# A change to a kernel

A Trainium2 kernel in Tile for eight cores. Each change is traced through the code before it is run; then its result is given, and at the end why.

## The inputs

From the reference program:

~~~python
kernel_name = 'mk_recurrent_d1_jaxref_r8_b316b1'
~~~

The reference program's inputs, by name, type and shape, before any split over the cores:

~~~text
L0_attn_u: bfloat16 [4, 256, 256]
L0_attn_W_in: bfloat16 [1156, 256]
L0_attn_W_conv: bfloat16 [640, 1, 4]
L0_attn_b_conv: bfloat16 [640]
L0_attn_dt_bias: bfloat16 [4]
L0_attn_A_log: bfloat16 [4]
L0_attn_D: bfloat16 [4]
L0_attn_norm_w: bfloat16 [512]
L0_attn_W_out: bfloat16 [256, 512]
L0_ffn_wg: bfloat16 [256, 8]
L0_ffn_fc1_w: bfloat16 [8, 256, 1024]
L0_ffn_fc1_b: bfloat16 [8, 1024]
L0_ffn_fc2_w: bfloat16 [8, 1024, 256]
L0_ffn_fc2_b: bfloat16 [8, 256]
~~~

## The kernel

This version passes the check below. Parts that the changes do not touch are left out, as marked.

~~~python
import numpy as np
import ml_dtypes
import concourse.bass as bass
import concourse.tile as tile
from concourse import mybir
from concourse.libnrt import PhysicalAddress, get_dma_mask_from_physical, logical_to_physical_core_id
BF = mybir.dt.bfloat16
F32 = mybir.dt.float32
ACT = mybir.ActivationFunctionType
ALU = mybir.AluOpType
AX = mybir.AxisListType
ET = mybir.EngineType
GROUPS = [list(range(8))]
def input_shard_spec():
    e8 = ("core_a", "core_b", "hbm")
    return {
        "L0_ffn_fc1_w": (e8, None, None),
        "L0_ffn_fc1_b": (e8, None),
        "L0_ffn_fc2_w": (e8, None, None),
        "L0_ffn_fc2_b": (e8, None),
        "L0_attn_dt_bias": ("hbm",),
        "L0_attn_A_log": ("hbm",),
# ... lines 23 to 25 left out
    }
def route(arm, r):
    chip = arm.logical - arm.logical % 8
    here = logical_to_physical_core_id(arm.logical, arm.node_id_4, trn_type="TRN2")
    there = logical_to_physical_core_id(chip + r, arm.node_id_4, trn_type="TRN2")
    pa = PhysicalAddress.from_phys(there, node_id=arm.node_id_4)
    return dict(pid=pa.pnc, routing_id=pa.rid, dma_engine_mask=get_dma_mask_from_physical(here, there))
def lanes(arm, src, dst):
    chip = arm.logical - arm.logical % 8
    a, b = (logical_to_physical_core_id(chip + r, arm.node_id_4, trn_type="TRN2") for r in (src, dst))
    return get_dma_mask_from_physical(a, b).bit_count()
def kernel(tc, ins, outs):
    nc = tc.nc
    u = ins["L0_attn_u"][:].flatten_outer_dims()
    w_in, w_conv, b_conv = ins["L0_attn_W_in"], ins["L0_attn_W_conv"], ins["L0_attn_b_conv"]
    out = outs[0]
    pt_d = nc.inline_tensor(np.eye(8, dtype=np.float32), name="ptab")
    V, S, G, T = nc.vector, nc.scalar, nc.gpsimd, nc.tensor
    with tc.sbuf_pool(name="sb", bufs=1) as sb, tc.psum_pool(name="ps", bufs=1) as ps:
        def pst(tag, name, shape=(128, 512), dtype=F32):
            return ps.tile(list(shape), dtype, name=name, tag=tag, bufs={"t": 2, "l": 1, "g": 2, "m": 3}[tag])
        def sbt(name, shape, dtype=BF):
            return sb.tile(list(shape), dtype, name=name)
        x = sbt("x", [128, 8, 256])
        ptab = sbt("ptabt", [128, 8], F32)
        xo = sbt("xo", [128, 256])
        wg = sbt("wg", [128, 2, 8])
        winx = sbt("winx", [128, 3, 256])
        winz = sbt("winz", [128, 2, 256])
        wdt = sbt("wdt", [2, 256])
# ... lines 56 to 63 left out
        b1 = sbt("b1", [128, 8])
        b2 = sbt("b2", [128, 256])
        bcv = sbt("bcv", [1, 640])
        ident = sbt("ident", [128, 128])
# ... lines 68 to 82 left out
        bcx = sbt("bcx", [128, 384])
        xr = u.rearrange("(n p) d -> p n d", p=128)
        sy = nc.sync.dma_start
        ysend = [sbt(f"ysend{q}", [128, 8, 128]) for q in range(2)]
        yrecv = [sbt(f"yrecv{q}", [128, 8, 128]) for q in range(2)]
        ssend = sbt("ssend", [128, 260])
        srecv = sbt("srecv", [128, 260])
        full = sbt("full", [128, 8, 256])
        def bc128(ap):
            return ap[:].unsqueeze(0).to_broadcast([128, 2])
        G.memset(b2[:], 0.0)
        with tc.manual_schedule(engines={ET.SP}):
            sy(out=wg[:], in_=ins["L0_ffn_wg"][:, :].rearrange("(k p) e -> p k e", p=128))
            for q in (0, 2):
                sy(out=x[:, 2 * q:2 * q + 2, :], in_=xr[:, 2 * q:2 * q + 2, :])
            sy(out=winx[:, 2, :], in_=w_in[1024:1152, :])
            sy(out=wcv[:], in_=w_conv[:, 0, :].rearrange("(t p) k -> p t k", p=128))
            pid = nc.sync.partition_id()
            par = pid % 2
            sy(out=winx[:, 0:2, :], in_=w_in[bass.ds(par * 256 + 512, 256), :].rearrange("(t p) d -> p t d", p=128))
            sy(out=alog[:], in_=bc128(ins["L0_attn_A_log"]))
            sy(out=dtb[:], in_=bc128(ins["L0_attn_dt_bias"]))
            sy(out=fc1[:], in_=ins["L0_ffn_fc1_w"][0].rearrange("(k p) h -> p k h", p=128))
            sy(out=b1[:], in_=ins["L0_ffn_fc1_b"][0].rearrange("(p m) -> p m", m=8))
            sy(out=bcv[:], in_=b_conv[:].unsqueeze(0))
            sy(out=winz[:], in_=w_in[bass.ds(par * 256, 256), :].rearrange("(t p) d -> p t d", p=128))
            sy(out=nwr[:], in_=ins["L0_attn_norm_w"][:].rearrange("(c p) -> c p", p=128))
            sy(out=wout[:], in_=ins["L0_attn_W_out"][:, :].rearrange("(t p) c -> p t c", p=128))
            sy(out=b2[0:1, :], in_=ins["L0_ffn_fc2_b"][:, :])
            sy(out=fc2[:], in_=ins["L0_ffn_fc2_w"][0].rearrange("(p m) d -> p m d", m=8))
            sy(out=dpar[:], in_=bc128(ins["L0_attn_D"]))
            sy(out=xo[:], in_=u[bass.ds(pid * 128, 128), :])
        ENG = {ET.PE, ET.Activation, ET.DVE, ET.Pool}
        with tc.manual_schedule(engines=ENG):
            for q in (1, 3):
                S.dma_start(out=x[:, 2 * q:2 * q + 2, :], in_=xr[:, 2 * q:2 * q + 2, :])
            S.preload_act_table_set("natural_log_exp_and_others")
            apid = nc.scalar.partition_id()
            apar = apid % 2
            S.dma_start(out=ptab[:], in_=pt_d[bass.ds(apid, 1), :].to_broadcast([128, 8]))
            S.dma_start(out=wdt[:], in_=w_in[bass.ds(apar * 2 + 1152, 2), :])
            V.memset(zero[:], 0.0)
            V.memset(mean_w[:], 1.0 / 256.0)
            V.memset(ones[:], 1.0)
# ... lines 127 to 144 left out
            pp = ppid % 2
            def tri(out_, in_, step, cm, op, fill, n=128):
                G.affine_select(out=out_, in_=in_, pattern=[[step, n]], compare_op=op, fill=fill, base=0, channel_multiplier=cm)
            tri(ident[:], ones[:, 0:128], -1, 1, ALU.is_equal, 0.0)
            G.iota(iota[:], pattern=[[1, 256]], base=-256, channel_multiplier=0, allow_small_or_imprecise_dtypes=True)
            tri(ustr[:], ones[:, 0:128], 1, -1, ALU.is_gt, 0.0)
            tri(lstr[:], ones[:, 0:128], -1, 1, ALU.is_gt, 0.0)
            G.tensor_scalar(out=n256[:], in0=ident[:], scalar1=-256.0, scalar2=None, op0=ALU.mult)
            tri(uif[:], ones[:, 0:128], 1, -1, ALU.is_ge, 0.0)
            t2 = sbt("t2", [128, 2])
            G.tensor_tensor(out=t2[:], in0=ident[:, 0:2], in1=ident[:, 2:4], op=ALU.add)
            G.tensor_tensor(out=t2[:], in0=t2[:], in1=ident[:, 4:6], op=ALU.add)
            sel = sbt("sel", [128, 2, 128])
            G.tensor_copy(out=sel[:], in_=t2[:].unsqueeze(2).to_broadcast([128, 2, 128]))
            G.tensor_scalar(out=maskn[:, 0:128], in0=lstr[:], scalar1=-1e30, scalar2=None, op0=ALU.mult)
            G.tensor_scalar(out=maskn[:, 256:384], in0=lstr[:], scalar1=-1e30, scalar2=None, op0=ALU.mult)
            dz = pst("m", "dz")
            def dummy(n, w=512):
                for _ in range(n):
                    T.matmul(dz[:, 0:w], zero[:, 0:128], zero[:, 0:w], start=True, stop=True)
            dummy(2)
            st = sbt("st", [128, 8, 6], F32)
            xT = sbt("xT", [128, 2, 1024])
            lg_sb = sbt("lgs", [128, 8, 10], F32)
            def x_t(q, e):
                tp = pst("t" if q < 2 else "m", f"xtp{q}", (128, 2, 256), BF)
                for k in range(2):
                    for jj in range(2):
                        T.transpose(tp[:, k, jj * 128:(jj + 1) * 128], x[:, 2 * q + jj, k * 128:(k + 1) * 128], ident[:])
                if e is S:
                    S.copy(out=xT[:, :, q * 256:(q + 1) * 256], in_=tp[:])
                else:
                    V.tensor_copy(out=xT[:, :, q * 256:(q + 1) * 256], in_=tp[:])
            def stats(j):
                V.bn_stats(out=st[:, j, :], in_=x[:, j, :])
            wmp = pst("l", "wmp", (128, 8))
            for k in range(2):
                T.matmul(wmp[:], mean_w[:], wg[:, k, :], start=(k == 0), stop=(k == 1))
            r0 = sbt("r0", [128, 2, 8], F32)
            wgo = sbt("wgo", [128, 2, 3, 8], F32)
            V.tensor_tensor(out=r0[:], in0=wg[:], in1=wmp[:].unsqueeze(1).to_broadcast([128, 2, 8]), op=ALU.subtract)
            V.tensor_copy(out=wgs[:, :, 0, 0:8], in_=r0[:])
            V.tensor_tensor(out=r0[:], in0=r0[:], in1=wgs[:, :, 0, 0:8], op=ALU.subtract)
            V.tensor_copy(out=wgs[:, :, 1, 0:8], in_=r0[:])
            V.tensor_tensor(out=wgs[:, :, 2, 0:8], in0=r0[:], in1=wgs[:, :, 1, 0:8], op=ALU.subtract)
            x_t(0, S)
            stats(0)
            stats(1)
            x_t(1, S)
            x_t(2, V)
            V.tensor_tensor(out=wgo[:], in0=wgs[:, :, :, 0:8],
                            in1=ptab[:].unsqueeze(1).unsqueeze(1).to_broadcast([128, 2, 3, 8]), op=ALU.mult)
            x_t(3, S)
            with nc.allow_low_precision("one-hot sum is exact"):
                V.tensor_reduce(out=wgs[:, :, :, 8:9], in_=wgo[:], axis=AX.X, op=ALU.add)
            stats(2)
            stats(3)
            lg = pst("l", "lg", (128, 8, 30))
            def logits(q):
                for j in (2 * q, 2 * q + 1):
                    for k in range(2):
                        T.matmul(lg[:, j, :], xT[:, k, j * 128:(j + 1) * 128], wgs[:, k].rearrange("p t e -> p (t e)"),
                                 start=(k == 0), stop=(k == 1))
            winT = sbt("winT", [128, 2, 640])
            wdT = sbt("wdT", [128, 2, 2])
            wbp = pst("t", "wbp", (128, 2, 386), BF)
            for q in range(4):
                logits(q)
            for k in range(2):
                T.transpose(wbp[:, k, 384:386], wdt[:, k * 128:(k + 1) * 128], ident[0:2, 0:2])
                T.transpose(wbp[:, k, 256:384], winx[:, 2, k * 128:(k + 1) * 128], ident[:])
            dummy(3)
            wdm = pst("m", "wdm", (128, 2))
            ss = sbt("ss", [128, 4], F32)
            sj = sbt("sj", [128, 256])
            for j in range(4, 8):
                S.activation(out=sj[:], in_=x[:, j, :], func=ACT.Square, accum_out=ss[:, j - 4:j - 3])
            S.copy(out=wdT[:], in_=wbp[:, :, 384:386])
            wdr = sbt("wdr", [128, 2, 2], F32)
            wds = sbt("wds", [128, 2, 2, 2])
            wdmS = sbt("wdmS", [128, 2], F32)
            V.tensor_reduce(out=lg_sb[:], in_=lg[:].rearrange("p n (t e) -> p n e t", t=3), axis=AX.X, op=ALU.add)
            gt = sbt("gt", [128, 8, 8])
            V.tensor_tensor(out=gt[:], in0=lg_sb[:, :, 0:8], in1=lg_sb[:, :, 8:9].to_broadcast([128, 8, 8]), op=ALU.is_gt)
            smv = lg_sb[:, 4:8, 9:10]
            V.tensor_scalar(out=st[:, 4:8, 1:2], in0=smv, scalar1=1.0 / 256.0, scalar2=None, op0=ALU.mult)
            mu = sbt("mu", [128, 8, 1], F32)
            df = sbt("df", [128, 8, 1], F32)
# ... lines 233 to 253 left out
            G.tensor_tensor(out=wdr[:], in0=wdT[:], in1=wdmS[:].unsqueeze(1).to_broadcast([128, 2, 2]), op=ALU.subtract)
            G.tensor_copy(out=wds[:, :, 0, :], in_=wdr[:])
            G.tensor_tensor(out=wds[:, :, 1, :], in0=wdr[:], in1=wds[:, :, 0, :], op=ALU.subtract)
            V.tensor_tensor(out=df[:], in0=st[:, :, 1:2], in1=st[:, :, 4:5], op=ALU.subtract)
            V.tensor_tensor(out=m2[:, 0:4], in0=st[:, 0:4, 2:3], in1=st[:, 0:4, 5:6], op=ALU.add)
            V.tensor_tensor(out=m2[:, 4:8, 0], in0=sm2[:], in1=ss[:], op=ALU.add)
            V.scalar_tensor_tensor(out=df[:], in0=df[:], scalar=64.0, in1=df[:], op0=ALU.mult, op1=ALU.mult)
            V.tensor_tensor(out=mu[:], in0=st[:, :, 1:2], in1=st[:, :, 4:5], op=ALU.add)
            posc = sbt("posc", [128, 8], F32)
            V.tensor_reduce(out=posc[:], in_=pos[:].rearrange("p s n -> p n s"), axis=AX.X, op=ALU.min)
            V.tensor_tensor(out=m2[:], in0=m2[:], in1=df[:], op=ALU.add)
            for k in range(2):
                for t in range(2):
                    T.transpose(wbp[:, k, t * 128:(t + 1) * 128], winx[:, t, k * 128:(k + 1) * 128], ident[:])
            dt_p = pst("m", "dt_p", (128, 2, 4))
            for j in range(2):
                for k in range(2):
                    T.matmul(dt_p[:, j, :], xT[:, k, bass.ds(pb * 256 + j * 128, 128)], wds[:, k].rearrange("p t h -> p (t h)"),
                             start=(k == 0), stop=(k == 1))
            S.activation(out=lv[:], in_=m2[:, :, 0], func=ACT.Ln, scale=1.0 / 256.0, bias=epst[:])
            S.activation(out=rs[:], in_=lv[:], func=ACT.Exp, scale=-0.5)
            aug = sbt("aug", [128, 8, 6])
            S.copy(out=aug[:, :, 0], in_=rs[:])
            S.copy(out=winT[:, :, 256:640], in_=wbp[:, :, 0:384])
            wcx = sbt("wcx", [128, 3, 4])
            S.copy(out=wcx[:, 2, :], in_=wcv[:, 4, :])
            S.copy(out=wcx[:, 0:2, :], in_=wcv[:, bass.ds(apar * 2, 2), :])
            S.copy(out=bcx[0:1, 0:256], in_=bcv[:, bass.ds(apar * 256, 256)])
            S.copy(out=bcx[0:1, 256:384], in_=bcv[:, 512:640])
            aexp = sbt("aexp", [128, 2], F32)
            S.activation(out=aexp[:], in_=alog[:], func=ACT.Exp)
            P = sbt("P", [128, 8, 256])
            def onehot(e, j):
                e.tensor_scalar(out=P[:, j, :], in0=iota[:], scalar1=posc[:, j:j + 1], scalar2=None, op0=ALU.is_equal)
            dps = [pst("g", f"dp{i}", (128, 256)) for i in range(2)]
            PT = sbt("PT", [128, 2, 1024])
            ptp = [pst("t" if i == 0 else "m", f"ptp{i}", (128, 1024), BF) for i in range(2)]
            def p_t(j):
                for i in range(2):
                    T.transpose(ptp[i][:, j * 128:(j + 1) * 128], P[:, j, i * 128:(i + 1) * 128], ident[:])
            def disp(j):
                for i in range(2):
                    T.matmul(dps[i][:], P[:, j, i * 128:(i + 1) * 128], x[:, j, :], start=(j == 0), stop=(j == 7))
# ... lines 297 to 305 left out
            onehot(V, 3)
            V.tensor_tensor(out=aug[:, :, 1], in0=rs[:], in1=aug[:, :, 0], op=ALU.subtract)
            V.tensor_copy(out=aug[:, :, 2], in_=nmr[:])
            onehot(V, 4)
            V.tensor_tensor(out=aug[:, :, 3], in0=nmr[:], in1=aug[:, :, 2], op=ALU.subtract)
            onehot(V, 5)
            onehot(V, 6)
            V.tensor_reduce(out=m1[:], in_=lg_sb[:, :, 0:8], axis=AX.X, op=ALU.max)
            V.tensor_reduce(out=v22(dv0), in_=dt_p[:].rearrange("p j (t h) -> p j h t", t=2), axis=AX.X, op=ALU.add)
            V.tensor_tensor(out=qd[:], in0=lg_sb[:, :, 0:9], in1=m1[:].unsqueeze(2).to_broadcast([128, 8, 9]), op=ALU.subtract)
            V.tensor_tensor(out=v22(dv), in0=v22(dv0), in1=rs[:, bass.ds(vb * 2, 2)].unsqueeze(2).to_broadcast([128, 2, 2]), op=ALU.mult)
            V.tensor_tensor(out=qd[:], in0=qd[:], in1=rs[:].unsqueeze(2).to_broadcast([128, 8, 9]), op=ALU.mult)
            V.tensor_tensor(out=v22(dv), in0=v22(dv), in1=dtb[:].unsqueeze(1).to_broadcast([128, 2, 2]), op=ALU.add)
            V.scalar_tensor_tensor(out=da[:], in0=dv[:], scalar=-1.0, in1=dv[:], op0=ALU.mult, op1=ALU.min)
            for j in range(6):
                disp(j)
            sl_p = pst("l", "sl_p", (128, 2, 4))
            for i in range(2):
                for jj in range(8):
                    T.matmul(sl_p[:, i, :], P[:, jj, i * 128:(i + 1) * 128], aug[:, jj, 0:4], start=(jj == 0), stop=(jj == 7))
            disp(6)
            disp(7)
            sl = sbt("sl", [128, 4], F32)
            ex = sbt("ex", [128, 8, 9], F32)
            S.activation(out=de[:], in_=da[:], func=ACT.Exp)
            dn = sbt("dn", [128, 2, 256])
            V.tensor_scalar(out=du[:], in0=de[:], scalar1=1.0, scalar2=None, op0=ALU.add)
            V.tensor_reduce(out=sl[:], in_=sl_p[:].rearrange("p i (a t) -> p (i a) t", t=2), axis=AX.X, op=ALU.add)
            V.tensor_scalar(out=dn[:, 0, :], in0=dps[0][:], scalar1=sl[:, 0:1], scalar2=sl[:, 1:2], op0=ALU.mult, op1=ALU.add)
            S.activation(out=ex[:], in_=qd[:], func=ACT.Exp)
            S.activation(out=dl[:], in_=du[:], func=ACT.Ln)
            S.activation(out=dn[:, 1, :], in_=dps[1][:], func=ACT.Identity, scale=sl[:, 2:3], bias=sl[:, 3:4])
            S.preload_act_table_set("gelu_and_others")
            for j in range(5):
                p_t(j)
            dT = sbt("dT", [128, 2, 256])
            dtp = pst("t", "dtp", (128, 2, 256), BF)
            for i in range(2):
                for k in range(2):
                    T.transpose(dtp[:, k, i * 128:(i + 1) * 128], dn[:, i, k * 128:(k + 1) * 128], ident[:])
            xnm = sbt("xnm", [128, 2, 256])
            def own_norm(j):
                V.tensor_scalar(out=xnm[:, j, :], in0=x[:, bass.ds(vb * 2 + j, 1), :].rearrange("p a f -> p (a f)"),
                                scalar1=rs[:, bass.ds(vb * 2 + j, 1)], scalar2=nmr[:, bass.ds(vb * 2 + j, 1)],
                                op0=ALU.mult, op1=ALU.add)
            own_norm(0)
            V.tensor_copy(out=dT[:], in_=dtp[:])
            own_norm(1)
            b1f = sbt("b1f", [128, 8], F32)
            G.tensor_copy(out=b1f[:], in_=b1[:])
            diag = sbt("diag", [128, 12, 128])
            def mk_diag(t0, t1):
                n = (t1 - t0) * 4
                G.tensor_tensor(out=diag[:, t0 * 4:t1 * 4], in0=ident[:].unsqueeze(1).to_broadcast([128, n, 128]),
                                in1=wcx[:, t0:t1].rearrange("p t k -> p (t k)").unsqueeze(2).to_broadcast([128, n, 128]), op=ALU.mult)
            mk_diag(2, 3)
            mk_diag(0, 2)
            G.memset(full[:], 0.0)
            mtp = pst("m", "mtp", (128, 2, 2, 128), BF)
            zs = sbt("zs", [128, 2, 256])
            zt = sbt("zt", [128, 2, 256])
            wzp = pst("m", "wzp", (128, 2, 256), BF)
            xmT = sbt("xmT", [128, 2, 256])
            def mamba_t():
                for j in range(2):
                    for k in range(2):
                        T.transpose(mtp[:, k, j, :], xnm[:, j, k * 128:(k + 1) * 128], ident[:])
                for k in range(2):
                    for t in range(2):
                        T.transpose(wzp[:, k, t * 128:(t + 1) * 128], winz[:, t, k * 128:(k + 1) * 128], ident[:])
            def softplus():
                V.tensor_scalar(out=dd[:], in0=du[:], scalar1=-1.0, scalar2=1e-30, op0=ALU.add, op1=ALU.add)
                V.tensor_copy(out=PT[:, 0, :], in_=ptp[0][:])
                V.reciprocal(out=dr[:], in_=dd[:])
                V.tensor_copy(out=xmT[:], in_=mtp[:].rearrange("p k j l -> p k (j l)"))
                V.tensor_copy(out=PT[:, 1, :], in_=ptp[1][:])
                V.tensor_tensor(out=dr[:], in0=dr[:], in1=de[:], op=ALU.mult)
                V.tensor_copy(out=winT[:, :, 0:256], in_=wzp[:])
                V.scalar_tensor_tensor(out=dq[:], in0=dl[:], scalar=1e-30, in1=dr[:], op0=ALU.add, op1=ALU.mult)
                V.scalar_tensor_tensor(out=dt[:], in0=dv[:], scalar=0.0, in1=dq[:], op0=ALU.max, op1=ALU.add)
                V.scalar_tensor_tensor(out=adt[:], in0=v22(dt), scalar=-1.0,
                                       in1=aexp[:].unsqueeze(1).to_broadcast([128, 2, 2]), op0=ALU.mult, op1=ALU.mult)
            adt = sbt("adt", [128, 2, 2], F32)
            def proj(ts):
                xp = pst("m", f"xp{ts[0]}", (128, 2, 256))
                for i, t in enumerate(ts):
                    for k in range(2):
                        T.matmul(xp[:, i, :], winT[:, k, 256 + t * 128:384 + t * 128], xmT[:, k, :], start=(k == 0), stop=(k == 1))
                V.tensor_copy(out=xpre[:, ts[0]:ts[0] + len(ts), 4:260], in_=xp[:, 0:len(ts), :])
# ... lines 395 to 397 left out
            hT = sbt("hT", [128, 8, 256])
            def ffn1(mm):
                hp = pst("g", f"hp{mm}", (128, 2, 256))
                for i in range(2):
                    m = mm * 2 + i
                    for k in range(2):
                        T.matmul(hp[:, i, :], fc1[:, k, m:1024:8], dT[:, k, :], start=(k == 0), stop=(k == 1))
                for i in range(2):
                    m = mm * 2 + i
                    S.activation(out=hT[:, m, :], in_=hp[:, i, :], func=ACT.Gelu, bias=b1f[:, m:m + 1])
            ffn1(0)
            for j in range(5, 8):
                p_t(j)
            ffn1(1)
            mamba_t()
            softplus()
            ffn1(2)
            ffn1(3)
            proj((2,))
            proj((0, 1))
            ads = sbt("ads", [128, 2, 3, 2])
            ar = sbt("ar", [128, 2, 2], F32)
            G.tensor_copy(out=ads[:, :, 0, :], in_=adt[:])
            G.tensor_tensor(out=ar[:], in0=adt[:], in1=ads[:, :, 0, :], op=ALU.subtract)
            G.tensor_copy(out=ads[:, :, 1, :], in_=ar[:])
            G.tensor_tensor(out=ads[:, :, 2, :], in0=ar[:], in1=ads[:, :, 1, :], op=ALU.subtract)
            e8 = sbt("e8", [128, 8, 8], F32)
            for j in range(8):
                V.max(out=e8[:, j, :], in_=ex[:, j, 0:8])
            z8 = sbt("z8", [128, 8], F32)
            V.tensor_reduce(out=z8[:], in_=ex[:, :, 0:8], axis=AX.X, op=ALU.add)
            p1 = sbt("p1", [128, 8], F32)
            gs = sbt("gs", [128, 8], F32)
            ga = sbt("ga", [128, 8], F32)
            cown = sbt("cown", [128, 2, 2], F32)
            nwc = sbt("nwc", [128, 2], F32)
            zp = pst("m", "zp", (128, 2, 256))
            for t in range(2):
                for k in range(2):
                    T.matmul(zp[:, t, :], winT[:, k, t * 128:(t + 1) * 128], xmT[:, k, :], start=(k == 0), stop=(k == 1))
            nw_p = pst("t", "nw_p", (128, 2), BF)
            T.transpose(nw_p[:], nwr[:], ident[0:2, 0:2])
            wop = pst("t", "wop", (128, 2, 256), BF)
            for c in range(2):
                for t in range(2):
                    T.transpose(wop[:, c, t * 128:(t + 1) * 128], wout[:, t, c * 128:(c + 1) * 128], ident[:])
            cc_p = pst("l", "cc_p", (128, 2, 3, 2))
            av = lambda j: ads[:, j].rearrange("p t h -> p (t h)")
            T.matmul(cc_p[:, 0].rearrange("p t h -> p (t h)"), uif[:], av(0), start=True, stop=True)
            T.matmul(cc_p[:, 1].rearrange("p t h -> p (t h)"), uif[:], av(1), start=True, stop=False)
            T.matmul(cc_p[:, 1].rearrange("p t h -> p (t h)"), ones[:, 0:128], av(0), start=False, stop=True)
            V.reciprocal(out=p1[:], in_=z8[:])
            V.tensor_tensor(out=gs[:], in0=e8[:, :, 0], in1=e8[:, :, 1], op=ALU.add)
            V.tensor_scalar(out=nwc[:], in0=nw_p[:], scalar1=128.0 ** 0.5, scalar2=None, op0=ALU.mult)
            V.tensor_tensor(out=gs[:], in0=gs[:], in1=p1[:], op=ALU.mult)
            V.tensor_tensor(out=ga[:], in0=ex[:, :, 8], in1=p1[:], op=ALU.mult)
            V.tensor_reduce(out=cown[:], in_=cc_p[:].rearrange("p j t h -> p j h t"), axis=AX.X, op=ALU.add)
            V.tensor_scalar(out=gs[:], in0=gs[:], scalar1=1e-9, scalar2=None, op0=ALU.max)
            S.activation(out=zt[:], in_=zp[:], func=ACT.Tanh, scale=0.5)
            V.reciprocal(out=gs[:], in_=gs[:])
            V.scalar_tensor_tensor(out=zs[:], in0=zt[:], scalar=1.0, in1=zp[:], op0=ALU.add, op1=ALU.mult)
            V.tensor_tensor(out=ga[:], in0=ga[:], in1=gs[:], op=ALU.mult)
            csv = csb[:, :, 0:6].rearrange("p j (t h) -> p j t h", t=3)
            cr1 = sbt("cr1", [128, 2, 2], F32)
            bias = sbt("bias", [128, 2, 2], F32)
            G.tensor_copy(out=csv[:, :, 0, :], in_=cown[:])
            G.tensor_tensor(out=cr1[:], in0=cown[:], in1=csv[:, :, 0, :], op=ALU.subtract)
            G.tensor_copy(out=csv[:, :, 1, :], in_=cr1[:])
            G.tensor_tensor(out=csv[:, :, 2, :], in0=cr1[:], in1=csv[:, :, 1, :], op=ALU.subtract)
            G.tensor_scalar(out=bias[:], in0=cown[:], scalar1=-1.0, scalar2=None, op0=ALU.mult)
            dph = sbt("dph", [128, 2], F32)
            G.tensor_scalar(out=dph[:], in0=dpar[:], scalar1=0.5, scalar2=None, op0=ALU.mult)
            dI = sbt("dI", [128, 2, 128])
            G.tensor_tensor(out=dI[:], in0=ident[:].unsqueeze(1).to_broadcast([128, 2, 128]),
                            in1=dph[:].unsqueeze(2).to_broadcast([128, 2, 128]), op=ALU.mult)
            bcp = pst("m", "bcp", (128, 256))
            for k in range(4):
                T.matmul(bcp[:], diag[:, 8 + k, :], xpre[:, 2, 1 + k:257 + k], start=(k == 0), stop=False)
            T.matmul(bcp[:], bcx[:, 256:384], ones[:], start=False, stop=True)
            cp = pst("m", "cp", (128, 2, 256))
            for t in range(2):
                for k in range(4):
                    T.matmul(cp[:, t, :], diag[:, t * 4 + k, :], xpre[:, t, 1 + k:257 + k], start=(k == 0), stop=False)
                T.matmul(cp[:, t, :], bcx[:, t * 128:(t + 1) * 128], ones[:], start=False, stop=True)
            S.activation(out=th[:, 2, :], in_=bcp[:], func=ACT.Tanh, scale=0.5)
            V.tensor_copy(out=aug[:, :, 4], in_=ga[:])
            V.tensor_tensor(out=aug[:, :, 5], in0=ga[:], in1=aug[:, :, 4], op=ALU.subtract)
            for i in range(2):
                V.scalar_tensor_tensor(out=bc[:, i, :], in0=th[i * 64:(i + 1) * 64, 2, :], scalar=1.0, in1=bcp[i * 64:(i + 1) * 64, :],
                                       op0=ALU.add, op1=ALU.mult)
            woT = sbt("woT", [128, 2, 256])
            for c in range(2):
# ... lines 490 to 493 left out
            for i in range(2):
                for j in range(8):
                    T.matmul(gc_p[:, i, :], P[:, j, i * 128:(i + 1) * 128], aug[:, j, 4:6], start=(j == 0), stop=(j == 7))
            ct_p = pst("t", "ct_p", (128, 2, 128), BF)
            for j in range(2):
                T.transpose(ct_p[:, j, :], csb[:, j], ident[:])
# ... lines 500 to 504 left out
            eo = sbt("eo", [128, 2, 256])
            def ffn2(i):
                ep = pst("g", f"ep{i}", (128, 256))
                T.matmul(ep[:], ones[:, 0:128], b2[:], start=True, stop=False)
                for m in range(8):
                    T.matmul(ep[:], hT[:, m, i * 128:(i + 1) * 128], fc2[:, m, :], start=False, stop=(m == 7))
                if i == 0:
                    V.tensor_scalar(out=eo[:, i, :], in0=ep[:], scalar1=gc[:, i:i + 1], scalar2=None, op0=ALU.mult)
                else:
                    S.activation(out=eo[:, i, :], in_=ep[:], func=ACT.Copy, scale=gc[:, i:i + 1])
# ... lines 515 to 520 left out
            E = sbt("E", [128, 2, 384])
# ... lines 522 to 532 left out
            xtk = sbt("xtk", [128, 4, 128])
            V.tensor_tensor(out=xtk[:], in0=xkp[:], in1=dt[:].unsqueeze(2).to_broadcast([128, 4, 128]), op=ALU.mult)
            ffn2(1)
            MT = sbt("MT", [128, 2, 384])
# ... lines 537 to 539 left out
            for h in range(2):
                T.matmul(y_p[:, h, :], dI[:, h, :], xc[:, h, :], start=True, stop=False)
                T.matmul(y_p[:, h, :], xtk[:, h, :], MT[:, h, 0:256], start=False, stop=False)
                T.matmul(y_p[:, h, 128:256], xtk[:, 2 + h, :], MT[:, h, 256:384], start=False, stop=True)
            gT = sbt("gT", [128, 2, 256])
            V.tensor_tensor(out=gT[:], in0=y_p[:], in1=zs[:], op=ALU.mult)
            def scatter(q):
                ev = [(0, 4, "g", S), (4, 6, "g", S), (6, 8, "t", V)]
                for a, b, tag, e in ev:
                    yp = pst(tag, f"yp{q}{a}", (128, b - a, 128))
                    for j in range(a, b):
                        for c in range(2):
                            T.matmul(yp[:, j - a, :], PT[:, c, j * 128:(j + 1) * 128], eo[:, c, q * 128:(q + 1) * 128],
                                     start=(c == 0), stop=(c == 1))
                    if e is V:
                        V.tensor_copy(out=ysend[q][:, a:b, :], in_=yp[:])
                    else:
                        S.copy(out=ysend[q][:, a:b, :], in_=yp[:])
            gsq = sbt("gsq", [128, 2, 256])
            scatter(0)
            V.tensor_tensor(out=gsq[:], in0=gT[:], in1=gT[:], op=ALU.mult)
            so_p = pst("m", "so_p", (128, 256))
            mo_p = pst("t", "mo_p", (128, 1))
            for c in range(2):
                T.matmul(so_p[:], gT[:, c, bass.ds((1 - pp) * 128, 128)], woT[:, c, :], start=(c == 0), stop=(c == 1))
            S.copy(out=ssend[:, 0:256], in_=so_p[:])
            scatter(1)
            for c in range(2):
                T.matmul(mo_p[:], gsq[:, c, bass.ds((1 - pp) * 128, 128)], ones[:, 0:1], start=(c == 0), stop=(c == 1))
            V.memset(ssend[:, 258:260], 0.0)
            V.tensor_copy(out=ssend[:, 256:257], in_=mo_p[:])
            V.tensor_tensor(out=ssend[:, 257:258], in0=mo_p[:], in1=ssend[:, 256:257], op=ALU.subtract)
        with tc.collective(replica_groups=GROUPS, shared_outs=[yrecv[0][:], yrecv[1][:], srecv[:]], sems=4, stream="a") as cc:
            ya, yb, pair, done = cc.sems
            n = cc.remote_dma_broadcast_einops(yrecv[0][:], ysend[0][:], remote_sem=ya, rearrange="R p S f -> S p R f")
            for arm in tc.SwitchCoreId([ET.Pool]):
# ... lines 576 to 624 left out
~~~

## The check

Each version is built for the chip and then run in the instruction-level simulator with its race detector on. The run must end, and the outputs must be finite and agree with the reference within bounds. A version can fail by a data race, a semaphore race, a deadlock, NaN or inf, wrong values, a read of memory that it has not written, or a refusal by the build. The simulator fills memory that was never written with NaN and refuses most reads of bytes that still belong to an earlier tile. Tile gives a tile its slot at its first write; tiles of one tag take their slots in the order in which the code first writes them, while other ready work may be reordered; a deadlock over slots is found when the kernel is built. The race detector takes semaphore waits and drains, with what follows from them, as order. Queue order serves between TensorE's matmuls and transposes, except in the row-tile case below; on another engine it does not order a compute instruction's write after an earlier compute instruction's read, whatever the distance. It also counts as data races, when nothing orders them, two engines on one PSUM bank and 32-partition quadrant, reads included; two matmuls from different row tiles of one tiling mode into one bank and quadrant; and two Pool instructions in which different Q7 cores both read or both write the same 16 partitions, the cores being counted from each operand's start partition. A wait on an engine's compute instruction covers its earlier compute instructions. Most reads of SBUF or PSUM bytes last written under another tensor's name are refused, padding included.

## Change 1, to the kernel above

~~~diff
--- before.py
+++ after.py
@@ -92,13 +92,14 @@
             return ap[:].unsqueeze(0).to_broadcast([128, 2])
         G.memset(b2[:], 0.0)
         with tc.manual_schedule(engines={ET.SP}):
-            sy(out=wg[:], in_=ins["L0_ffn_wg"][:, :].rearrange("(k p) e -> p k e", p=128))
-            for q in (0, 2):
+            for q in range(4):
                 sy(out=x[:, 2 * q:2 * q + 2, :], in_=xr[:, 2 * q:2 * q + 2, :])
+            pid = nc.sync.partition_id()
+            sy(out=ptab[:], in_=pt_d[bass.ds(pid, 1), :].to_broadcast([128, 8]))
+            par = pid % 2
+            sy(out=wdt[:], in_=w_in[bass.ds(par * 2 + 1152, 2), :])
             sy(out=winx[:, 2, :], in_=w_in[1024:1152, :])
             sy(out=wcv[:], in_=w_conv[:, 0, :].rearrange("(t p) k -> p t k", p=128))
-            pid = nc.sync.partition_id()
-            par = pid % 2
             sy(out=winx[:, 0:2, :], in_=w_in[bass.ds(par * 256 + 512, 256), :].rearrange("(t p) d -> p t d", p=128))
             sy(out=alog[:], in_=bc128(ins["L0_attn_A_log"]))
             sy(out=dtb[:], in_=bc128(ins["L0_attn_dt_bias"]))
@@ -114,13 +115,10 @@
             sy(out=xo[:], in_=u[bass.ds(pid * 128, 128), :])
         ENG = {ET.PE, ET.Activation, ET.DVE, ET.Pool}
         with tc.manual_schedule(engines=ENG):
-            for q in (1, 3):
-                S.dma_start(out=x[:, 2 * q:2 * q + 2, :], in_=xr[:, 2 * q:2 * q + 2, :])
             S.preload_act_table_set("natural_log_exp_and_others")
+            S.dma_start(out=wg[:], in_=ins["L0_ffn_wg"][:, :].rearrange("(k p) e -> p k e", p=128))
             apid = nc.scalar.partition_id()
             apar = apid % 2
-            S.dma_start(out=ptab[:], in_=pt_d[bass.ds(apid, 1), :].to_broadcast([128, 8]))
-            S.dma_start(out=wdt[:], in_=w_in[bass.ds(apar * 2 + 1152, 2), :])
             V.memset(zero[:], 0.0)
             V.memset(mean_w[:], 1.0 / 256.0)
             V.memset(ones[:], 1.0)
@@ -158,6 +156,8 @@
             G.tensor_copy(out=sel[:], in_=t2[:].unsqueeze(2).to_broadcast([128, 2, 128]))
             G.tensor_scalar(out=maskn[:, 0:128], in0=lstr[:], scalar1=-1e30, scalar2=None, op0=ALU.mult)
             G.tensor_scalar(out=maskn[:, 256:384], in0=lstr[:], scalar1=-1e30, scalar2=None, op0=ALU.mult)
+            notme = sbt("notme", [128, 8], F32)
+            G.tensor_scalar(out=notme[:], in0=ptab[:], scalar1=-1.0, scalar2=1.0, op0=ALU.mult, op1=ALU.add)
             dz = pst("m", "dz")
             def dummy(n, w=512):
                 for _ in range(n):
@@ -177,19 +177,19 @@
                     V.tensor_copy(out=xT[:, :, q * 256:(q + 1) * 256], in_=tp[:])
             def stats(j):
                 V.bn_stats(out=st[:, j, :], in_=x[:, j, :])
+            x_t(0, S)
             wmp = pst("l", "wmp", (128, 8))
             for k in range(2):
                 T.matmul(wmp[:], mean_w[:], wg[:, k, :], start=(k == 0), stop=(k == 1))
             r0 = sbt("r0", [128, 2, 8], F32)
             wgo = sbt("wgo", [128, 2, 3, 8], F32)
+            stats(0)
+            stats(1)
             V.tensor_tensor(out=r0[:], in0=wg[:], in1=wmp[:].unsqueeze(1).to_broadcast([128, 2, 8]), op=ALU.subtract)
             V.tensor_copy(out=wgs[:, :, 0, 0:8], in_=r0[:])
             V.tensor_tensor(out=r0[:], in0=r0[:], in1=wgs[:, :, 0, 0:8], op=ALU.subtract)
             V.tensor_copy(out=wgs[:, :, 1, 0:8], in_=r0[:])
             V.tensor_tensor(out=wgs[:, :, 2, 0:8], in0=r0[:], in1=wgs[:, :, 1, 0:8], op=ALU.subtract)
-            x_t(0, S)
-            stats(0)
-            stats(1)
             x_t(1, S)
             x_t(2, V)
             V.tensor_tensor(out=wgo[:], in0=wgs[:, :, :, 0:8],
@@ -199,6 +199,7 @@
                 V.tensor_reduce(out=wgs[:, :, :, 8:9], in_=wgo[:], axis=AX.X, op=ALU.add)
             stats(2)
             stats(3)
+            dummy(1, 256)
             lg = pst("l", "lg", (128, 8, 30))
             def logits(q):
                 for j in (2 * q, 2 * q + 1):
@@ -213,7 +214,7 @@
             for k in range(2):
                 T.transpose(wbp[:, k, 384:386], wdt[:, k * 128:(k + 1) * 128], ident[0:2, 0:2])
                 T.transpose(wbp[:, k, 256:384], winx[:, 2, k * 128:(k + 1) * 128], ident[:])
-            dummy(3)
+            dummy(4)
             wdm = pst("m", "wdm", (128, 2))
             ss = sbt("ss", [128, 4], F32)
             sj = sbt("sj", [128, 256])
@@ -266,10 +267,6 @@
                 for t in range(2):
                     T.transpose(wbp[:, k, t * 128:(t + 1) * 128], winx[:, t, k * 128:(k + 1) * 128], ident[:])
             dt_p = pst("m", "dt_p", (128, 2, 4))
-            for j in range(2):
-                for k in range(2):
-                    T.matmul(dt_p[:, j, :], xT[:, k, bass.ds(pb * 256 + j * 128, 128)], wds[:, k].rearrange("p t h -> p (t h)"),
-                             start=(k == 0), stop=(k == 1))
             S.activation(out=lv[:], in_=m2[:, :, 0], func=ACT.Ln, scale=1.0 / 256.0, bias=epst[:])
             S.activation(out=rs[:], in_=lv[:], func=ACT.Exp, scale=-0.5)
             aug = sbt("aug", [128, 8, 6])
@@ -287,7 +284,6 @@
                 e.tensor_scalar(out=P[:, j, :], in0=iota[:], scalar1=posc[:, j:j + 1], scalar2=None, op0=ALU.is_equal)
             dps = [pst("g", f"dp{i}", (128, 256)) for i in range(2)]
             PT = sbt("PT", [128, 2, 1024])
-            ptp = [pst("t" if i == 0 else "m", f"ptp{i}", (128, 1024), BF) for i in range(2)]
             def p_t(j):
                 for i in range(2):
                     T.transpose(ptp[i][:, j * 128:(j + 1) * 128], P[:, j, i * 128:(i + 1) * 128], ident[:])
@@ -317,8 +313,14 @@
             V.tensor_tensor(out=qd[:], in0=qd[:], in1=rs[:].unsqueeze(2).to_broadcast([128, 8, 9]), op=ALU.mult)
             V.tensor_tensor(out=v22(dv), in0=v22(dv), in1=dtb[:].unsqueeze(1).to_broadcast([128, 2, 2]), op=ALU.add)
             V.scalar_tensor_tensor(out=da[:], in0=dv[:], scalar=-1.0, in1=dv[:], op0=ALU.mult, op1=ALU.min)
-            for j in range(6):
+            for j in range(4):
                 disp(j)
+            for j in range(2):
+                for k in range(2):
+                    T.matmul(dt_p[:, j, :], xT[:, k, bass.ds(pb * 256 + j * 128, 128)], wds[:, k].rearrange("p t h -> p (t h)"),
+                             start=(k == 0), stop=(k == 1))
+            disp(4)
+            disp(5)
             sl_p = pst("l", "sl_p", (128, 2, 4))
             for i in range(2):
                 for jj in range(8):
@@ -336,6 +338,7 @@
             S.activation(out=dl[:], in_=du[:], func=ACT.Ln)
             S.activation(out=dn[:, 1, :], in_=dps[1][:], func=ACT.Identity, scale=sl[:, 2:3], bias=sl[:, 3:4])
             S.preload_act_table_set("gelu_and_others")
+            ptp = [pst("t" if i == 0 else "l", f"ptp{i}", (128, 1024), BF) for i in range(2)]
             for j in range(5):
                 p_t(j)
             dT = sbt("dT", [128, 2, 256])
@@ -343,6 +346,21 @@
             for i in range(2):
                 for k in range(2):
                     T.transpose(dtp[:, k, i * 128:(i + 1) * 128], dn[:, i, k * 128:(k + 1) * 128], ident[:])
+            b1f = sbt("b1f", [128, 8], F32)
+            G.tensor_copy(out=b1f[:], in_=b1[:])
+            diag = sbt("diag", [128, 12, 128])
+            def mk_diag(t0, t1):
+                n = (t1 - t0) * 4
+                G.tensor_tensor(out=diag[:, t0 * 4:t1 * 4], in0=ident[:].unsqueeze(1).to_broadcast([128, n, 128]),
+                                in1=wcx[:, t0:t1].rearrange("p t k -> p (t k)").unsqueeze(2).to_broadcast([128, n, 128]), op=ALU.mult)
+            mk_diag(2, 3)
+            oth = sbt("oth", [128, 8, 8], F32)
+            om = sbt("om", [128, 8], F32)
+            z8 = sbt("z8", [128, 8], F32)
+            gs = sbt("gs", [128, 8], F32)
+            ga = sbt("ga", [128, 8], F32)
+            G.tensor_tensor(out=oth[:], in0=ex[:, :, 0:8], in1=notme[:].unsqueeze(1).to_broadcast([128, 8, 8]), op=ALU.mult)
+            mk_diag(0, 2)
             xnm = sbt("xnm", [128, 2, 256])
             def own_norm(j):
                 V.tensor_scalar(out=xnm[:, j, :], in0=x[:, bass.ds(vb * 2 + j, 1), :].rearrange("p a f -> p (a f)"),
@@ -351,15 +369,14 @@
             own_norm(0)
             V.tensor_copy(out=dT[:], in_=dtp[:])
             own_norm(1)
-            b1f = sbt("b1f", [128, 8], F32)
-            G.tensor_copy(out=b1f[:], in_=b1[:])
-            diag = sbt("diag", [128, 12, 128])
-            def mk_diag(t0, t1):
-                n = (t1 - t0) * 4
-                G.tensor_tensor(out=diag[:, t0 * 4:t1 * 4], in0=ident[:].unsqueeze(1).to_broadcast([128, n, 128]),
-                                in1=wcx[:, t0:t1].rearrange("p t k -> p (t k)").unsqueeze(2).to_broadcast([128, n, 128]), op=ALU.mult)
-            mk_diag(2, 3)
-            mk_diag(0, 2)
+            V.tensor_reduce(out=z8[:], in_=ex[:, :, 0:8], axis=AX.X, op=ALU.add)
+            V.tensor_reduce(out=om[:], in_=oth[:], axis=AX.X, op=ALU.max)
+            V.tensor_tensor(out=gs[:], in0=ex[:, :, 8], in1=om[:], op=ALU.add)
+            V.scalar_tensor_tensor(out=gs[:], in0=z8[:], scalar=1e-9, in1=gs[:], op0=ALU.mult, op1=ALU.max)
+            V.reciprocal(out=gs[:], in_=gs[:])
+            V.tensor_tensor(out=ga[:], in0=ex[:, :, 8], in1=gs[:], op=ALU.mult)
+            G.tensor_copy(out=aug[:, :, 4], in_=ga[:])
+            G.tensor_tensor(out=aug[:, :, 5], in0=ga[:], in1=aug[:, :, 4], op=ALU.subtract)
             G.memset(full[:], 0.0)
             mtp = pst("m", "mtp", (128, 2, 2, 128), BF)
             zs = sbt("zs", [128, 2, 256])
@@ -378,7 +395,6 @@
                 V.tensor_copy(out=PT[:, 0, :], in_=ptp[0][:])
                 V.reciprocal(out=dr[:], in_=dd[:])
                 V.tensor_copy(out=xmT[:], in_=mtp[:].rearrange("p k j l -> p k (j l)"))
-                V.tensor_copy(out=PT[:, 1, :], in_=ptp[1][:])
                 V.tensor_tensor(out=dr[:], in0=dr[:], in1=de[:], op=ALU.mult)
                 V.tensor_copy(out=winT[:, :, 0:256], in_=wzp[:])
                 V.scalar_tensor_tensor(out=dq[:], in0=dl[:], scalar=1e-30, in1=dr[:], op0=ALU.add, op1=ALU.mult)
@@ -411,6 +427,7 @@
             ffn1(1)
             mamba_t()
             softplus()
+            S.copy(out=PT[:, 1, :], in_=ptp[1][:])
             ffn1(2)
             ffn1(3)
             proj((2,))
@@ -421,14 +438,6 @@
             G.tensor_tensor(out=ar[:], in0=adt[:], in1=ads[:, :, 0, :], op=ALU.subtract)
             G.tensor_copy(out=ads[:, :, 1, :], in_=ar[:])
             G.tensor_tensor(out=ads[:, :, 2, :], in0=ar[:], in1=ads[:, :, 1, :], op=ALU.subtract)
-            e8 = sbt("e8", [128, 8, 8], F32)
-            for j in range(8):
-                V.max(out=e8[:, j, :], in_=ex[:, j, 0:8])
-            z8 = sbt("z8", [128, 8], F32)
-            V.tensor_reduce(out=z8[:], in_=ex[:, :, 0:8], axis=AX.X, op=ALU.add)
-            p1 = sbt("p1", [128, 8], F32)
-            gs = sbt("gs", [128, 8], F32)
-            ga = sbt("ga", [128, 8], F32)
             cown = sbt("cown", [128, 2, 2], F32)
             nwc = sbt("nwc", [128, 2], F32)
             zp = pst("m", "zp", (128, 2, 256))
@@ -446,17 +455,10 @@
             T.matmul(cc_p[:, 0].rearrange("p t h -> p (t h)"), uif[:], av(0), start=True, stop=True)
             T.matmul(cc_p[:, 1].rearrange("p t h -> p (t h)"), uif[:], av(1), start=True, stop=False)
             T.matmul(cc_p[:, 1].rearrange("p t h -> p (t h)"), ones[:, 0:128], av(0), start=False, stop=True)
-            V.reciprocal(out=p1[:], in_=z8[:])
-            V.tensor_tensor(out=gs[:], in0=e8[:, :, 0], in1=e8[:, :, 1], op=ALU.add)
             V.tensor_scalar(out=nwc[:], in0=nw_p[:], scalar1=128.0 ** 0.5, scalar2=None, op0=ALU.mult)
-            V.tensor_tensor(out=gs[:], in0=gs[:], in1=p1[:], op=ALU.mult)
-            V.tensor_tensor(out=ga[:], in0=ex[:, :, 8], in1=p1[:], op=ALU.mult)
             V.tensor_reduce(out=cown[:], in_=cc_p[:].rearrange("p j t h -> p j h t"), axis=AX.X, op=ALU.add)
-            V.tensor_scalar(out=gs[:], in0=gs[:], scalar1=1e-9, scalar2=None, op0=ALU.max)
             S.activation(out=zt[:], in_=zp[:], func=ACT.Tanh, scale=0.5)
-            V.reciprocal(out=gs[:], in_=gs[:])
             V.scalar_tensor_tensor(out=zs[:], in0=zt[:], scalar=1.0, in1=zp[:], op0=ALU.add, op1=ALU.mult)
-            V.tensor_tensor(out=ga[:], in0=ga[:], in1=gs[:], op=ALU.mult)
             csv = csb[:, :, 0:6].rearrange("p j (t h) -> p j t h", t=3)
             cr1 = sbt("cr1", [128, 2, 2], F32)
             bias = sbt("bias", [128, 2, 2], F32)
@@ -480,8 +482,6 @@
                     T.matmul(cp[:, t, :], diag[:, t * 4 + k, :], xpre[:, t, 1 + k:257 + k], start=(k == 0), stop=False)
                 T.matmul(cp[:, t, :], bcx[:, t * 128:(t + 1) * 128], ones[:], start=False, stop=True)
             S.activation(out=th[:, 2, :], in_=bcp[:], func=ACT.Tanh, scale=0.5)
-            V.tensor_copy(out=aug[:, :, 4], in_=ga[:])
-            V.tensor_tensor(out=aug[:, :, 5], in0=ga[:], in1=aug[:, :, 4], op=ALU.subtract)
             for i in range(2):
                 V.scalar_tensor_tensor(out=bc[:, i, :], in0=th[i * 64:(i + 1) * 64, 2, :], scalar=1.0, in1=bcp[i * 64:(i + 1) * 64, :],
                                        op0=ALU.add, op1=ALU.mult)
@@ -543,6 +543,10 @@
                 T.matmul(y_p[:, h, 128:256], xtk[:, 2 + h, :], MT[:, h, 256:384], start=False, stop=True)
             gT = sbt("gT", [128, 2, 256])
             V.tensor_tensor(out=gT[:], in0=y_p[:], in1=zs[:], op=ALU.mult)
+            gsq = sbt("gsq", [128, 2, 256])
+            so_p = pst("m", "so_p", (128, 256))
+            mo_p = pst("t", "mo_p", (128, 1))
+            V.tensor_tensor(out=gsq[:], in0=gT[:], in1=gT[:], op=ALU.mult)
             def scatter(q):
                 ev = [(0, 4, "g", S), (4, 6, "g", S), (6, 8, "t", V)]
                 for a, b, tag, e in ev:
@@ -555,20 +559,16 @@
                         V.tensor_copy(out=ysend[q][:, a:b, :], in_=yp[:])
                     else:
                         S.copy(out=ysend[q][:, a:b, :], in_=yp[:])
-            gsq = sbt("gsq", [128, 2, 256])
             scatter(0)
-            V.tensor_tensor(out=gsq[:], in0=gT[:], in1=gT[:], op=ALU.mult)
-            so_p = pst("m", "so_p", (128, 256))
-            mo_p = pst("t", "mo_p", (128, 1))
             for c in range(2):
                 T.matmul(so_p[:], gT[:, c, bass.ds((1 - pp) * 128, 128)], woT[:, c, :], start=(c == 0), stop=(c == 1))
             S.copy(out=ssend[:, 0:256], in_=so_p[:])
-            scatter(1)
             for c in range(2):
                 T.matmul(mo_p[:], gsq[:, c, bass.ds((1 - pp) * 128, 128)], ones[:, 0:1], start=(c == 0), stop=(c == 1))
             V.memset(ssend[:, 258:260], 0.0)
             V.tensor_copy(out=ssend[:, 256:257], in_=mo_p[:])
             V.tensor_tensor(out=ssend[:, 257:258], in0=mo_p[:], in1=ssend[:, 256:257], op=ALU.subtract)
+            scatter(1)
         with tc.collective(replica_groups=GROUPS, shared_outs=[yrecv[0][:], yrecv[1][:], srecv[:]], sems=4, stream="a") as cc:
             ya, yb, pair, done = cc.sems
             n = cc.remote_dma_broadcast_einops(yrecv[0][:], ysend[0][:], remote_sem=ya, rearrange="R p S f -> S p R f")
~~~

### Trace

1. The diff, in order.
 - SP block: the `wg` load leaves; all four `x` chunks are loaded on SP; `ptab` and `wdt` are loaded there with `pid` and `par`, now computed earlier.
 - ScalarE head: the two `x` loads and the `ptab` and `wdt` loads go; the `wg` load arrives.
 - GpSimd: new `notme` [128, 8] F32 from `ptab`.
 - `x_t(0, S)`, `stats(0)` and `stats(1)` move ahead of the `r0` chain; `dummy(1, 256)` is added and `dummy(3)` becomes `dummy(4)`, all on `dz` (tag "m").
 - The four matmuls into `dt_p` (tag "m") move from just after the `pst` call to between `disp(3)` and `disp(4)`.
 - `ptp` is created later, and `ptp[1]` changes from tag "m" to tag "l".
 - `b1f`, `diag` and `mk_diag` move up; `oth`, `om`, `z8`, `gs`, `ga` form a new gate calculation, and `aug[:, :, 4]` and `aug[:, :, 5]` are written by GpSimd.
 - `PT[:, 1, :]` is evacuated by ScalarE after `softplus()`.
 - The old `e8`, `p1` gate lines are removed.
 - `gsq`, `so_p`, `mo_p` are declared earlier; `scatter(1)` moves behind the `mo_p` work.

2. Loads. Is every moved load still traced before its first reader? `sy(out=ptab[:], ...)` and `sy(out=wdt[:], ...)` stand in the SP block, which precedes the ENG block. `pid = nc.sync.partition_id()` stands above its first use, and `par = pid % 2` above the `wdt` load. `S.dma_start(out=wg[:], ...)` precedes `T.matmul(wmp[:], mean_w[:], wg[:, k, :], ...)`. `apar` remains for `wcx` and `bcx`. No element is lost: `for q in range(4)` covers x indices 0:2, 2:4, 4:6 and 6:8.

3. `notme`. Operands are SBUF, on GpSimd, with `ptab` written by the SP load. The value is 1 - ptab, hence 0 for the own expert and 1 elsewhere. Legal and initialised.

4. Front reordering. Tag "t" first writes: `xtp0`, `xtp1`, `wbp`. Tag "l": `wmp`, then `lg`. `lg` takes the single "l" slot once the `r0` subtraction has read `wmp`; that VectorE line depends on `wg` and the `wmp` matmuls only, with `stats(0)` and `stats(1)` ahead of it depending on x. `dummy(1, 256)` writes `dz[:, 0:256]` with `start=True, stop=True`; `dz` is already allocated and nothing printed reads it. No cycle there.

5. The `dt_p` matmuls. The tile is created by `dt_p = pst("m", "dt_p", (128, 2, 4))`, which at the call gives it no slot. Who writes it? In the old text, the loop directly below the call: j=0,k=0 with start, j=0,k=1 with stop, then j=1 the same. In the new text these four matmuls come after `for j in range(4): disp(j)`.
 Who reads it? `V.tensor_reduce(out=v22(dv0), in_=dt_p[:].rearrange("p j (t h) -> p j h t", t=2), axis=AX.X, op=ALU.add)`. Is that line moved too? The diff has no hunk over it. The hunk that moves the matmuls in begins at the context line `V.tensor_tensor(out=qd[:], in0=qd[:], in1=rs[:]...`, which stands three lines below the reduce.

6. The new order written out, from `onehot(V, 6)`: reduce of `m1`; reduce of `dt_p` into `dv0`; `qd` subtract; `dv` multiply; `qd` multiply; `dv` add `dtb`; `da`; `disp(0)` to `disp(3)`; the four `dt_p` matmuls; `disp(4)`, `disp(5)`. So the reader is traced before every writer. Could the left-out lines 297 to 305 or 233 to 253 hold another write of `dt_p`? The first group precedes the reduce and is untouched by the diff; the old program had its full computation in the removed loop, and a write in 233 to 253 would precede the tile's creation. An extra write in 297 to 305 would have overwritten or doubled the value there, so none is expected.

7. Could dependency tracking repair the order? Dependencies come from the access history at the moment an instruction is traced. When the reduce is traced, `dt_p` has no writer, so no read-after-write edge and no wait on TensorE are made. The later matmuls instead gain a write-after-read edge on the reduce. By that edge the reduce executes before the matmuls on every run.

8. What the reduce sees. Tag "m" has 3 buffers with first writes `dz`, `xtp2`, `xtp3`, `wdm`, then `dt_p`. At the reduce, no matmul has given `dt_p` its data. Any bank it is resolved to holds an earlier tile (a transposed x tile, `wdm` or the dummy result), or bytes not written under the name `dt_p`. The check refuses such a read. If the slot is only obtained at the matmul while the matmul must follow the reduce, the builder could instead report a cycle; the printed text does not settle that, and the read before the write is the direct fault.

9. `ptp[1]` in tag "l". Sequence: `sl_p`, `ptp1`, `cc_p`. `p_t(0)` needs the slot after the `sl` reduce on VectorE, which needs only the `sl_p` matmuls issued earlier. `cc_p` needs `S.copy(out=PT[:, 1, :], in_=ptp[1][:])`, which follows `ffn1(1)` on ScalarE and needs `p_t(7)`, issued before `ffn1(1)`. `cc_p` matmuls come after `ffn1(3)`. That chain is acyclic. Size: 1024 BF elements are 2048 bytes, one bank.

10. New gate arithmetic. Old: ga = (ex8/z8) / max((e0+e1)/z8, 1e-9), that is ex8 / max(e0+e1, 1e-9·z8). New: ex8 / max(ex8+om, 1e-9·z8), where `om` is the largest other expert. If the own expert is in the top two, ex8+om equals e0+e1. If it is not, the token is not selected by the printed `is_gt` gate path (its fill-in lines are left out). Values agree for used tokens. `ex` is written by ScalarE before `oth` reads it; all operands are SBUF.

11. `aug` columns 4 and 5 are written by GpSimd from `ga`, read later by `gc_p` matmuls; the second instruction reads column 4 on the same partitions, hence the same core. `gsq`, `so_p`, `mo_p` move declarations only; `so_p` is written after `scatter(0)`, `mo_p` after its "t" tile, `ysend[1]` still before the collective.

12. Weighing. Steps 2 to 4 and 9 to 11 show no fault. Step 6 does, on every schedule: `dt_p` is read by VectorE before the code writes it. The forecast is a refused read of unwritten or foreign PSUM bytes; a build-time cycle or refusal is the less likely form.

Verdict before the run: it reads memory that it has not written, or goes out of bounds (chance of passing: 4 in 100).

### Result

The version read memory that it had not written, or went out of bounds.

~~~text
concourse.bass_interp.WorkerFailure: Worker process crashed during simulation: 1 (exit code 1), 2 (exit code 1), 3 (exit code 1), 4 (exit code 1), 5 (exit code 1), 6 (exit code 1), 7 (exit code 1), 8 (exit code 1)
Worker 1 raised RuntimeError: Attempt to read data for psum tensor dt_p_337 (id: 11) accessed memory that's potentially conflicting with
- xtp3_248 (line 46, id: 6)
(The other workers' errors are in this exception's `raised`, and on stderr.)
~~~

## Trying a fix

Step 6 found this fault and step 8 its form. In the message, `dt_p_337` is the tile read by the `dv0` reduce, and `xtp3_248` is the tag "m" tile whose bytes still lie there. The repair must trace the four matmuls before that reduce, still behind `disp(3)`.

~~~diff
--- before.py
+++ after.py
@@ -308,4 +308,10 @@
             onehot(V, 6)
             V.tensor_reduce(out=m1[:], in_=lg_sb[:, :, 0:8], axis=AX.X, op=ALU.max)
+            for j in range(4):
+                disp(j)
+            for j in range(2):
+                for k in range(2):
+                    T.matmul(dt_p[:, j, :], xT[:, k, bass.ds(pb * 256 + j * 128, 128)], wds[:, k].rearrange("p t h -> p (t h)"),
+                             start=(k == 0), stop=(k == 1))
             V.tensor_reduce(out=v22(dv0), in_=dt_p[:].rearrange("p j (t h) -> p j h t", t=2), axis=AX.X, op=ALU.add)
             V.tensor_tensor(out=qd[:], in0=lg_sb[:, :, 0:9], in1=m1[:].unsqueeze(2).to_broadcast([128, 8, 9]), op=ALU.subtract)
@@ -314,10 +320,4 @@
             V.tensor_tensor(out=v22(dv), in0=v22(dv), in1=dtb[:].unsqueeze(1).to_broadcast([128, 2, 2]), op=ALU.add)
             V.scalar_tensor_tensor(out=da[:], in0=dv[:], scalar=-1.0, in1=dv[:], op0=ALU.mult, op1=ALU.min)
-            for j in range(4):
-                disp(j)
-            for j in range(2):
-                for k in range(2):
-                    T.matmul(dt_p[:, j, :], xT[:, k, bass.ds(pb * 256 + j * 128, 128)], wds[:, k].rearrange("p t h -> p (t h)"),
-                             start=(k == 0), stop=(k == 1))
             disp(4)
             disp(5)
~~~

The reduce now follows all four writes of `dt_p` and waits for TensorE. TensorE keeps the changed order: `disp(0)` to `disp(3)`, the `dt_p` matmuls, `disp(4)`. No one-hot write is printed between the old and new places, so `P` is ready, and nothing before the reduce needs its result. Tag "m" gains no tile. The remaining risk is a fault further on that the early stop hid, perhaps in the new gate or in `ptp[1]` under tag "l"; steps 9 to 11 found none. Chance of passing: 88 in 100.

The patched version passed the check.

The pass confirms that the matmuls ahead of the reduce close the fault; the patched version was not run on a chip. The patch cures it and keeps `disp(3)`, `dt_p`, `disp(4)` on TensorE. The cause's "must trace the four matmuls before that reduce, still behind `disp(3)`" overstates the second half: ahead of `disp(0)` they would serve too, giving up that part of the change. Moving the reduce and its dependents below the matmuls is another place to mend.

## Why change 1 failed

The deciding rule is the check's: most reads of bytes that still belong to an earlier tile are refused, a VectorE reduce's among them. Before the change, the matmuls stood directly below `dt_p = pst("m", "dt_p", (128, 2, 4))`, ahead of the reduce. A chip would be harmed too, though this was not run: `dv0` would be formed from stale PSUM data, and the step sizes that follow from it would be wrong.

The trace in hindsight. Steps 5 and 6 decided it: the reader was not moved with its four writers.

Two steps are false. Step 9 says the `sl` reduce "needs only the `sl_p` matmuls issued earlier". `V.tensor_scalar(out=du[:], in0=de[:], ...)` stands ahead of it on VectorE and waits for ScalarE's `de`, so the reduce waits for that as well. The chain stays acyclic. Step 11 says that `gsq`, `so_p`, `mo_p` "move declarations only", but the instruction `V.tensor_tensor(out=gsq[:], in0=gT[:], in1=gT[:], op=ALU.mult)` moves too, from behind `scatter(0)` to ahead of it. That is harmless, since it still follows the write of `gT` and precedes the `mo_p` matmuls that read `gsq`.

The result settles step 8's doubt: the program was built and simulated, so no build-time cycle came first. It also bears out step 8's list, which had transposed x tiles among the possible earlier ones. Step 6 rested partly on a guess about left-out lines, and step 10 on the left-out routing lines. The patched version passes with the other edits kept.

To carry over. When the instructions that fill a tile are moved later in the code, find every reader of what they write and check that it still stands after them.
